# A change to a kernel

A Trainium2 kernel in raw Bass. Each change is traced through the code before it is run; then its result is given, and at the end why.

## The inputs

From the reference program:

~~~python
kernel_name = 'mk_seq_postln_d1_jaxref_r4_5dc73c'
_drawn_inputs = setup_inputs
def setup_inputs(seed: int=0):
    np.random.seed(seed)
    _w = jnp.asarray
    def _L0_attn_setup():
        import jax, jax.numpy as jnp
        import numpy as np
        B, L, D = (8, 1024, 256)
        key = jax.random.key(seed)
        k1, k2, k3, k4, k5 = jax.random.split(key, 5)
        s = 1.0 / np.sqrt(D)
        return {'x': jax.random.normal(k1, (B, L, D), dtype=jnp.float32), 'Wg': jax.random.uniform(k2, (1, D), dtype=jnp.float32, minval=-s, maxval=s), 'bg': jax.random.uniform(k3, (1,), dtype=jnp.float32, minval=-s, maxval=s), 'Wout': jax.random.uniform(k4, (D, D), dtype=jnp.float32, minval=-s, maxval=s), 'bout': jax.random.uniform(k5, (D,), dtype=jnp.float32, minval=-s, maxval=s)}
    _L0_attn_in = _L0_attn_setup()
    def _L0_ffn_setup():
        import jax, jax.numpy as jnp
        import numpy as np
        DIM = 256
        def _reference_tuple_inner(x, W_r, W_k, W_v, mu_r, mu_k):
            B, T, C = x.shape
            x_prev = jnp.concatenate([jnp.zeros((B, 1, C), x.dtype), x[:, :-1, :]], axis=1)
            xr = mu_r * x + (1.0 - mu_r) * x_prev
            xk = mu_k * x + (1.0 - mu_k) * x_prev
            r = jax.nn.sigmoid(jnp.einsum('btc,dc->btd', xr, W_r))
            k = jnp.einsum('btc,dc->btd', xk, W_k)
            k_act = jnp.square(jax.nn.relu(k))
            out = r * jnp.einsum('btc,dc->btd', k_act, W_v)
            new_state = x[:, -1, :]
            return (out, new_state)
        key = jax.random.key(seed)
        ks = jax.random.split(key, 6)
        B, T, C = (8, 512, DIM)
        x = jax.random.normal(ks[0], (B, T, C), dtype=jnp.float32)
        s = 1.0 / np.sqrt(C)
        W_r = jax.random.uniform(ks[1], (C, C), jnp.float32, -s, s)
        W_k = jax.random.uniform(ks[2], (C, C), jnp.float32, -s, s)
        W_v = jax.random.uniform(ks[3], (C, C), jnp.float32, -s, s)
        mu_r = jax.random.uniform(ks[4], (C,), jnp.float32)
        mu_k = jax.random.uniform(ks[5], (C,), jnp.float32)
        return {'x': x, 'W_r': W_r, 'W_k': W_k, 'W_v': W_v, 'mu_r': mu_r, 'mu_k': mu_k}
    _L0_ffn_in = _L0_ffn_setup()
    _d = {'L0_attn_x': _L0_attn_in['x'], 'L0_attn_Wg': _L0_attn_in['Wg'], 'L0_attn_bg': _L0_attn_in['bg'], 'L0_attn_Wout': _L0_attn_in['Wout'], 'L0_attn_bout': _L0_attn_in['bout'], 'L0_ffn_W_r': _L0_ffn_in['W_r'], 'L0_ffn_W_k': _L0_ffn_in['W_k'], 'L0_ffn_W_v': _L0_ffn_in['W_v'], 'L0_ffn_mu_r': _L0_ffn_in['mu_r'], 'L0_ffn_mu_k': _L0_ffn_in['mu_k']}
    _x0 = _d['L0_attn_x']
    _d['L0_attn_x'] = jax.random.normal(jax.random.fold_in(jax.random.key(seed), 1), (2, 2048, 256), dtype=_x0.dtype)
    del _x0
    return _d
def setup_inputs(seed=0):
    import zlib
    import numpy as np
    out = dict(_drawn_inputs(seed))
    spreads = {}
    factors = {'L0_ffn_W_r': 3.084, 'L0_ffn_mu_r': 6.452}
    for name, (base, spread) in spreads.items():
        noise = np.random.default_rng([zlib.crc32(name.encode()), seed]).standard_normal(out[name].shape)
        drawn = base * np.exp(spread * noise) if base else spread * noise
        out[name] = jnp.asarray(drawn.astype(out[name].dtype))
    for name, factor in factors.items():
        out[name] = (out[name] * factor).astype(out[name].dtype)
    return out
~~~

## The kernel

This version passes the check below.

~~~python
from contextlib import ExitStack
import concourse.bass as bass
from concourse import mybir
P = 128
GROUP = 512
TILES = GROUP // P
ALU = mybir.AluOpType
ACT = mybir.ActivationFunctionType
F32 = mybir.dt.float32
F32R = mybir.dt.float32r
EPS = 1e-5
LO_ROW = 32
WARM_UP = (10, 6, 12)
class Step:
    def __init__(self, j, b):
        self.j, self.b = j, b
    def after(self, n=1):
        return Step(self.j + (self.b + n) // 2, (self.b + n) % 2)
    def count(self, each=1, part=None):
        return (self.j * 2 + self.b) * each + (each if part is None else part)
def build(nc, x, Wg, bg, WoutT, bout, WrT, WkT, WvT, mus, out):
    B, T, C = x.shape
    HALVES = C // P
    STEPS = B * T // GROUP
    assert B == 2 and C == 2 * P and T % GROUP == 0 and STEPS >= 6
    x_steps = x.rearrange("b (j k p) c -> b j p k c", p=P, k=TILES)
    out_steps = out.rearrange("b (j k p) c -> b j p k c", p=P, k=TILES)
    def rows(w):
        return w.rearrange("(h p) n -> p h n", p=P)
    with ExitStack() as ctx:
        def sb(name, shape, dtype=F32):
            return ctx.enter_context(nc.sbuf_tensor(name, shape, dtype))
        def psum(name, shape):
            return ctx.enter_context(nc.psum_tensor(name, shape, F32))
        def sem(name):
            return ctx.enter_context(nc.semaphore(name))
        wout = sb("wout", [P, HALVES, C])
        wk = sb("wk", [P, HALVES, C])
        wr = sb("wr", [P, HALVES, C])
        wv = sb("wv", [P, HALVES, C])
        wg_rows = sb("wg_rows", [P, C])
        wout_hi = sb("wout_hi", [P, HALVES, C], F32R)
        wout_lo = sb("wout_lo", [P, HALVES, C], F32R)
        wk_hi = sb("wk_hi", [P, HALVES, C], F32R)
        wk_lo = sb("wk_lo", [P, HALVES, C], F32R)
        wv_hi = sb("wv_hi", [P, HALVES, C], F32R)
        wv_lo = sb("wv_lo", [P, HALVES, C], F32R)
        bout_row = sb("bout_row", [P, C])
        bout_parts = sb("bout_parts", [P, C], F32R)
        bout_hi = sb("bout_hi", [P, C], F32R)
        ones = sb("ones", [P, P], F32R)
        bg_col = sb("bg_col", [P, 1])
        mu = sb("mu", [P, 2, HALVES])
        one_minus_mu = sb("one_minus_mu", [P, 2, HALVES])
        ident = sb("ident", [P, P])
        minus_half = sb("minus_half", [P, TILES])
        minus_one = sb("minus_one", [P, TILES])
        eps = sb("eps", [P, TILES])
        settled_pool = sb("settled_pool", [P, 1])
        settled_dve = sb("settled_dve", [P, 1])
        x_tok = [sb(f"x_tok{b}", [P, TILES, C]) for b in range(2)]
        gated_x = [sb(f"gated_x{b}", [P, TILES, C]) for b in range(2)]
        gate = [sb(f"gate{b}", [P, 3, TILES]) for b in range(2)]
        decay = [sb(f"decay{b}", [P, GROUP]) for b in range(2)]
        hidden = [sb(f"hidden{b}", [P, HALVES, GROUP]) for b in range(2)]
        y_tok = [sb(f"y_tok{b}", [P, TILES, C]) for b in range(2)]
        shifted = [sb(f"shifted{b}", [P, 2, HALVES, GROUP + 1]) for b in range(2)]
        z2 = [sb(f"z2_{b}", [P, TILES, C]) for b in range(2)]
        out_last = sb("out_last", [P, TILES, C])
        out_tok = [sb(f"out_tok{b}", [P, TILES, C]) for b in range(2)]
        dot_terms = sb("dot_terms", [P, 2, TILES, C])
        z1 = sb("z1", [P, TILES, C])
        stats = sb("stats", [P, 2, TILES, 6])
        moments = sb("moments", [P, 2, TILES, 2])
        norm = sb("norm", [P, 2, 4, TILES])
        mixed = sb("mixed", [P, 2, HALVES, GROUP])
        mixed_hi = sb("mixed_hi", [P, HALVES, GROUP], F32R)
        mixed_lo = sb("mixed_lo", [P, HALVES, GROUP], F32R)
        hidden_hi = [sb(f"hidden_hi{b}", [P, HALVES, GROUP], F32R) for b in range(2)]
        hidden_lo = [sb(f"hidden_lo{b}", [P, HALVES, GROUP], F32R) for b in range(2)]
        relu_k = sb("relu_k", [P, HALVES, GROUP])
        k_act = sb("k_act", [P, HALVES, GROUP])
        k_hi = sb("k_hi", [P, HALVES, GROUP], F32R)
        k_lo = sb("k_lo", [P, HALVES, GROUP], F32R)
        r_gate = sb("r_gate", [P, TILES, C])
        rv = sb("rv", [P, TILES, C])
        pair_yT_r = [psum(f"pair_yT_r{h}", [P, GROUP]) for h in range(2)]
        pair_gx_attn = [psum(f"pair_gx_attn{h}", [P, GROUP]) for h in range(2)]
        pair_k_v = [psum(f"pair_k_v{h}", [P, GROUP]) for h in range(2)]
        decay_ps = [psum(f"decay_ps{b}", [P, GROUP]) for b in range(2)]
        s_x = [sem(f"s_x{b}") for b in range(2)]
        s_x_first = [sem(f"s_x_first{h}") for h in range(2)]
        s_gate_w = sem("s_gate_w")
        s_bout = sem("s_bout")
        s_wout = sem("s_wout")
        s_mu = sem("s_mu")
        s_wk = sem("s_wk")
        s_wr = sem("s_wr")
        s_wv = sem("s_wv")
        s_ident = sem("s_ident")
        s_const = sem("s_const")
        s_zeros = sem("s_zeros")
        s_omm = sem("s_omm")
        s_bias_zero = sem("s_bias_zero")
        s_bias_hi = sem("s_bias_hi")
        s_bias = sem("s_bias")
        s_wout_hi = sem("s_wout_hi")
        s_wout_lo = sem("s_wout_lo")
        s_wk_hi = sem("s_wk_hi")
        s_wk_lo = sem("s_wk_lo")
        s_wv_hi = sem("s_wv_hi")
        s_wv_lo = sem("s_wv_lo")
        s_dot = sem("s_dot")
        s_gate = sem("s_gate")
        s_one_minus = sem("s_one_minus")
        s_gx = sem("s_gx")
        s_decay_t = sem("s_decay_t")
        s_gx_t = sem("s_gx_t")
        s_decay = sem("s_decay")
        s_scan = sem("s_scan")
        s_hidden_hi = sem("s_hidden_hi")
        s_hidden_lo = sem("s_hidden_lo")
        s_attn = sem("s_attn")
        s_z1 = sem("s_z1")
        s_st1 = sem("s_st1")
        s_mom1 = sem("s_mom1")
        s_ln1 = sem("s_ln1")
        s_y = sem("s_y")
        s_yT = sem("s_yT")
        s_carry = sem("s_carry")
        s_shift = sem("s_shift")
        s_mix_k = sem("s_mix_k")
        s_mix_r = sem("s_mix_r")
        s_mixed_hi = sem("s_mixed_hi")
        s_mixed_lo = [sem(f"s_mixed_lo{h}") for h in range(2)]
        s_k = sem("s_k")
        s_relu = sem("s_relu")
        s_kact = sem("s_kact")
        s_k_hi = sem("s_k_hi")
        s_k_lo = sem("s_k_lo")
        s_r = sem("s_r")
        s_sig = sem("s_sig")
        s_v = sem("s_v")
        s_rv = sem("s_rv")
        s_z2 = sem("s_z2")
        s_st2 = sem("s_st2")
        s_mom2 = sem("s_mom2")
        s_ln2 = sem("s_ln2")
        s_out = sem("s_out")
        s_last_act = sem("s_last_act")
        s_last_dve = sem("s_last_dve")
        s_last_stored = [sem(f"s_last_stored{h}") for h in range(2)]
        s_stored = [sem(f"s_stored{b}") for b in range(2)]
        def starts(step, before):
            return isinstance(step.j, int) and 2 * step.j + step.b < before
        def all_steps(engine, body):
            body(Step(0, 0), STEPS - 1)
            with engine.Fori(0, STEPS // 2 - 2) as i:
                body(Step(i, 1), 3)
                body(Step(i, 1).after(1), 3)
            for n in range(STEPS - 3, STEPS):
                body(Step(n // 2, n % 2), STEPS - 1 - n)
        LAST = Step(STEPS // 2 - 1, 1)
        def y_banks(to_come):
            return pair_yT_r if to_come else pair_gx_attn
        def k_banks(to_come):
            return pair_k_v if to_come else pair_yT_r
        def r_banks(to_come):
            return pair_yT_r if to_come else pair_gx_attn
        def flat(t):
            return t[:, :, :].rearrange("p k c -> p (k c)")
        def pair(t, h):
            return t[:, 2 * h:2 * h + 2, :].rearrange("p k c -> p (k c)")
        block = ctx.enter_context(nc.Block())
        @block.sync
        def _(sp):
            def load(step):
                if not starts(step, 2):
                    sp.wait_ge(s_z1, step.after(-2).count(2))
                sp.dma_start(x_tok[step.b][:, :, :], x_steps[step.b, step.j]).then_inc(s_x[step.b], 16)
            def store(step):
                sp.wait_ge(s_out, step.count())
                sp.dma_start(out_steps[step.b, step.j], out_tok[step.b][:, :, :]).then_inc(s_stored[step.b], 16)
            def body(step, to_come):
                if to_come >= 3:
                    load(step.after(3))
                if not starts(step, 1):
                    store(step.after(-1))
            for b in range(2):
                sp.sem_inc(s_stored[b], 16)
            for h in range(2):
                sp.dma_start(x_tok[0][:, 2 * h:2 * h + 2, :], x_steps[0, 0][:, 2 * h:2 * h + 2, :]).then_inc(s_x_first[h], 16)
            sp.dma_start(wout[:, :, :], rows(WoutT)).then_inc(s_wout, 16)
            load(Step(0, 1))
            sp.dma_start(wk[:, :, :], rows(WkT)).then_inc(s_wk, 16)
            sp.dma_start(wv[:, :, :], rows(WvT)).then_inc(s_wv, 16)
            sp.dma_start(wr[:, :, :], rows(WrT)).then_inc(s_wr, 16)
            load(Step(1, 0))
            all_steps(sp, body)
            sp.wait_ge(s_last_dve, 1)
            sp.dma_start(out_steps[LAST.b, LAST.j][:, 2:4, :], out_last[:, 2:4, :]).then_inc(s_last_stored[1], 16)
            sp.wait_ge(s_stored[0], 16 * (STEPS // 2 + 1))
            sp.wait_ge(s_stored[1], 16 * (STEPS // 2))
            for h in range(2):
                sp.wait_ge(s_last_stored[h], 16)
        @block.gpsimd
        def _(pool):
            gp = nc.gpsimd
            gp.memset(ident[:, :], 0.0).then_inc(s_const, 1)
            pool.wait_ge(s_const, 1)
            gp.affine_select(out=ident[:, :], in_=ident[:, :], compare_op=ALU.not_equal, fill=1.0, base=0,
                             pattern=[[-1, P]], channel_multiplier=1).then_inc(s_ident, 1)
            for tile, value in ((minus_half, -0.5), (minus_one, -1.0), (eps, EPS)):
                gp.memset(tile[:, :], value).then_inc(s_const, 1)
            pool.wait_ge(s_const, 4)
            def split_mixed(step, h):
                pool.wait_ge(s_mixed_hi, step.count(2, h + 1))
                gp.tensor_tensor(mixed_lo[:, h, :], mixed[:, 0, h, :], mixed_hi[:, h, :].bitcast(F32),
                                 ALU.subtract).then_inc(s_mixed_lo[h], 1)
            def weight_low(w, w_hi, w_lo, s_high, s_low):
                pool.wait_ge(s_high, 1)
                gp.tensor_tensor(flat(w_lo), flat(w), flat(w_hi).bitcast(F32), ALU.subtract).then_inc(s_low, 1)
            def split_hidden(step):
                for h in range(HALVES):
                    pool.wait_ge(s_hidden_hi, step.count(2, h + 1))
                    gp.tensor_tensor(hidden_lo[step.b][:, h, :], hidden[step.b][:, h, :], hidden_hi[step.b][:, h, :].bitcast(F32),
                                     ALU.subtract).then_inc(s_hidden_lo, 1)
            def scale_and_offset(n, s_small, s_moments, step):
                pool.wait_ge(s_moments, step.count())
                gp.tensor_tensor(norm[:, n, 0, :], moments[:, n, :, 1], eps[:, :], ALU.add).then_inc(s_small, 1)
                gp.tensor_tensor(norm[:, n, 1, :], moments[:, n, :, 0], minus_one[:, :], ALU.mult).then_inc(s_small, 1)
                pool.wait_ge(s_small, step.count(4, 2))
                gp.tensor_tensor(norm[:, n, 2, :], norm[:, n, 0, :], minus_half[:, :], ALU.pow).then_inc(s_small, 1)
                pool.wait_ge(s_small, step.count(4, 3))
                gp.tensor_tensor(norm[:, n, 3, :], norm[:, n, 1, :], norm[:, n, 2, :], ALU.mult).then_inc(s_small, 1)
            def residual2(step):
                for h in range(2):
                    pool.wait_ge(s_rv, step.count(2, h + 1))
                    gp.tensor_tensor(pair(z2[step.b], h), pair(rv, h), pair(y_tok[step.b], h), ALU.add).then_inc(s_z2, 1)
            def norm2(step):
                if not starts(step, 2):
                    pool.wait_ge(s_stored[step.b], step.j * 16 + 16)
                pool.wait_ge(s_ln2, step.count(4, 4))
                gp.tensor_tensor(settled_pool[:, :], norm[:, 1, 3, 0:1], norm[:, 1, 2, 0:1], ALU.mult)
                for k in range(TILES):
                    last = gp.tensor_scalar(out_tok[step.b][:, k, :], z2[step.b][:, k, :], norm[:, 1, 2, k:k + 1],
                                            norm[:, 1, 3, k:k + 1], ALU.mult, ALU.add)
                last.then_inc(s_out, 1)
            def body(step, to_come):
                if to_come >= 1:
                    split_mixed(step, 0)
                if not starts(step, 1):
                    residual2(step.after(-1))
                if to_come >= 1:
                    scale_and_offset(0, s_ln1, s_mom1, step.after(1))
                if to_come >= 2:
                    split_hidden(step.after(2))
                if not starts(step, 1):
                    scale_and_offset(1, s_ln2, s_mom2, step.after(-1))
                    norm2(step.after(-1))
            weight_low(wout, wout_hi, wout_lo, s_wout_hi, s_wout_lo)
            weight_low(wk, wk_hi, wk_lo, s_wk_hi, s_wk_lo)
            weight_low(wv, wv_hi, wv_lo, s_wv_hi, s_wv_lo)
            scale_and_offset(0, s_ln1, s_mom1, Step(0, 0))
            all_steps(pool, body)
            scale_and_offset(1, s_ln2, s_mom2, LAST)
        @block.scalar
        def _(act):
            sc = nc.scalar
            sc.preload_act_table(ACT.Sigmoid)
            act.dma_start(wg_rows[:, :], Wg.to_broadcast([P, C])).then_inc(s_gate_w, 16)
            act.dma_start(bg_col[:, :], bg.rearrange("(a n) -> a n", a=1).to_broadcast([P, 1])).then_inc(s_gate_w, 16)
            for row in (0, LO_ROW):
                act.dma_start(bout_row[row:row + 1, :], bout.rearrange("(a n) -> a n", a=1)).then_inc(s_bout, 16)
            act.dma_start(mu[:, :, :], mus).then_inc(s_mu, 16)
            def gates(step):
                b = step.b
                act.wait_ge(s_dot, step.count(4))
                if not starts(step, 2):
                    act.wait_ge(s_decay_t, step.after(-2).count())
                    act.wait_ge(s_gx_t, step.after(-2).count(2))
                sc.activation(gate[b][:, 1, :], gate[b][:, 0, :], ACT.Sigmoid, bias=bg_col[:, 0:1]).then_inc(s_gate, 1)
                act.wait_ge(s_gate, step.count())
                sc.activation(gate[b][:, 2, :], gate[b][:, 1, :], ACT.Identity, scale=-1.0, bias=1.0).then_inc(s_one_minus, 1)
            def gated(step):
                b = step.b
                for k in range(TILES):
                    last = sc.activation(gated_x[b][:, k, :], x_tok[b][:, k, :], ACT.Copy, scale=gate[b][:, 1, k:k + 1])
                last.then_inc(s_gx, 1)
            def copy_decay(step):
                b = step.b
                act.wait_ge(s_decay_t, step.count())
                if not starts(step, 2):
                    act.wait_ge(s_scan, step.after(-2).count(2))
                sc.activation(decay[b][:, :], decay_ps[b][:, :], ACT.Copy).then_inc(s_decay, 1)
            def shift(step, banks):
                b = step.b
                w = shifted[b]
                if not starts(step, 2):
                    act.wait_ge(s_mix_r, step.after(-2).count(2))
                sc.activation(w[:, :, :, 0:1], w[:, :, :, GROUP:GROUP + 1], ACT.Copy).then_inc(s_carry, 1)
                act.wait_ge(s_carry, step.count())
                for h in range(HALVES):
                    act.wait_ge(s_yT, step.count(2, h + 1))
                    for n in range(2):
                        last = sc.activation(w[:, n, h, 1:GROUP + 1], banks[h][:, :], ACT.Copy,
                                             scale=one_minus_mu[:, n, h:h + 1])
                    last.then_inc(s_shift, 1)
            def mixed_high(step, h):
                act.wait_ge(s_mix_k, step.count(2, h + 1))
                sc.activation(mixed_hi[:, h, :], mixed[:, 0, h, :], ACT.Copy).then_inc(s_mixed_hi, 1)
            def weight_high(w, w_hi, s_loaded, s_high):
                act.wait_ge(s_loaded, 16)
                sc.activation(flat(w_hi), flat(w), ACT.Copy).then_inc(s_high, 1)
            def hidden_high(step):
                for h in range(HALVES):
                    act.wait_ge(s_scan, step.count(2, h + 1))
                    sc.activation(hidden_hi[step.b][:, h, :], hidden[step.b][:, h, :], ACT.Copy).then_inc(s_hidden_hi, 1)
            def norm1(step, tiles=range(TILES)):
                act.wait_ge(s_ln1, step.count(4))
                for k in tiles:
                    sc.activation(y_tok[step.b][:, k, :], z1[:, k, :], ACT.Identity, scale=norm[:, 0, 2, k:k + 1],
                                  bias=norm[:, 0, 3, k:k + 1]).then_inc(s_y, 1)
            def relu_squared(step, to_come):
                for h in range(HALVES):
                    act.wait_ge(s_k, step.count(2, h + 1))
                    sc.activation(relu_k[:, h, :], k_banks(to_come)[h][:, :], ACT.Relu).then_inc(s_relu, 1)
                if to_come >= 2:
                    copy_decay(step.after(2))
                for h in range(HALVES):
                    act.wait_ge(s_relu, step.count(2, h + 1))
                    sc.activation(k_act[:, h, :], relu_k[:, h, :], ACT.Square).then_inc(s_kact, 1)
                for h in range(HALVES):
                    act.wait_ge(s_kact, step.count(2, h + 1))
                    sc.activation(k_hi[:, h, :], k_act[:, h, :], ACT.Copy).then_inc(s_k_hi, 1)
            def r_sigmoid(step, banks, h):
                if banks is not pair_yT_r:
                    act.wait_ge(s_rv, step.after(-1).count(2))
                act.wait_ge(s_r, step.count(2, h + 1))
                sc.activation(pair(r_gate, h), banks[h][:, :], ACT.Sigmoid).then_inc(s_sig, 1)
            def body(step, to_come):
                shift(step, y_banks(to_come))
                mixed_high(step, 0)
                if to_come >= 2:
                    gates(step.after(2))
                mixed_high(step, 1)
                if to_come >= 2:
                    gated(step.after(2))
                relu_squared(step, to_come)
                if to_come == 1:
                    norm1(step.after(1), (0, 1))
                if to_come >= 2:
                    hidden_high(step.after(2))
                r_sigmoid(step, r_banks(to_come), 0)
                if to_come >= 2:
                    norm1(step.after(1))
                r_sigmoid(step, r_banks(to_come), 1)
            act.wait_ge(s_gate_w, 32)
            gates(Step(0, 0))
            weight_high(wout, wout_hi, s_wout, s_wout_hi)
            act.wait_ge(s_bout, 16 * 2)
            act.wait_ge(s_bias_zero, 2)
            sc.activation(bout_parts[0:1, :], bout_row[0:1, :], ACT.Copy).then_inc(s_bias, 1)
            sc.activation(bout_hi[LO_ROW:LO_ROW + 1, :], bout_row[LO_ROW:LO_ROW + 1, :], ACT.Copy).then_inc(s_bias_hi, 1)
            copy_decay(Step(0, 0))
            hidden_high(Step(0, 0))
            weight_high(wk, wk_hi, s_wk, s_wk_hi)
            weight_high(wv, wv_hi, s_wv, s_wv_hi)
            gates(Step(0, 1))
            gated(Step(0, 1))
            copy_decay(Step(0, 1))
            hidden_high(Step(0, 1))
            norm1(Step(0, 0), (0, 1))
            act.wait_ge(s_omm, 1)
            act.wait_ge(s_zeros, 4)
            all_steps(act, body)
            act.wait_ge(s_ln2, LAST.count(4))
            for k in (0, 1):
                last = sc.activation(out_last[:, k, :], z2[LAST.b][:, k, :], ACT.Identity,
                                     scale=norm[:, 1, 2, k:k + 1], bias=norm[:, 1, 3, k:k + 1])
            last.then_inc(s_last_act, 1)
            act.wait_ge(s_last_act, 1)
            act.dma_start(out_steps[LAST.b, LAST.j][:, 0:2, :], out_last[:, 0:2, :]).then_inc(s_last_stored[0], 16)
        @block.vector
        def _(dve):
            v = nc.vector
            def gate_dot(step, tiles=range(TILES)):
                b = step.b
                if not starts(step, 1):
                    dve.wait_ge(s_x[b], (step.j + b) * 16)
                if not starts(step, 2):
                    dve.wait_ge(s_gate, step.after(-2).count())
                for k in tiles:
                    if starts(step, 1) and k % 2 == 0:
                        dve.wait_ge(s_x_first[k // 2], 16)
                    v.tensor_tensor_reduce(out=dot_terms[:, b, k, :], in0=x_tok[b][:, k, :], in1=wg_rows[:, :],
                                           scale=1.0, scalar=0.0, op0=ALU.mult, op1=ALU.add,
                                           accum_out=gate[b][:, 0, k:k + 1]).then_inc(s_dot, 1)
            def scan(step):
                b = step.b
                dve.wait_ge(s_decay, step.count())
                if not starts(step, 2):
                    dve.wait_ge(s_scan, step.after(-2).count(2))
                    dve.wait_ge(s_hidden_hi, step.after(-2).count(2))
                    dve.wait_ge(s_hidden_lo, step.after(-2).count(2))
                for h in range(HALVES):
                    dve.wait_ge(s_gx_t, step.count(2, h + 1))
                    v.tensor_tensor_scan(hidden[b][:, h, :], decay[b][:, :], pair_gx_attn[h][:, :],
                                         hidden[b][:, h, GROUP - 1:GROUP], ALU.mult, ALU.add).then_inc(s_scan, 1)
            def residual2(step, h):
                dve.wait_ge(s_rv, step.count(2, h + 1))
                v.tensor_tensor(pair(z2[step.b], h), pair(rv, h), pair(y_tok[step.b], h), ALU.add).then_inc(s_z2, 1)
            def bn_stats(n, z, s_ready, s_st, step, h):
                dve.wait_ge(s_ready, step.count(2, h + 1))
                for k in (2 * h, 2 * h + 1):
                    last = v.bn_stats(stats[:, n, k, :], z[:, k, :])
                last.then_inc(s_st, 1)
            def bn_aggr(n, s_st, s_mom, step):
                dve.wait_ge(s_st, step.count(2))
                v.tensor_copy(settled_dve[:, :], stats[:, n, 0, 0:1])
                for k in range(TILES):
                    last = v.bn_aggr(moments[:, n, k, :], stats[:, n, k, :])
                last.then_inc(s_mom, 1)
            def tile_stats(n, z, s_ready, s_st, s_mom, step):
                for h in range(2):
                    bn_stats(n, z, s_ready, s_st, step, h)
                bn_aggr(n, s_st, s_mom, step)
            def residual1(step, h, banks=pair_gx_attn):
                dve.wait_ge(s_attn, step.count(2, h + 1))
                v.tensor_tensor(pair(z1, h), banks[h][:, :], pair(x_tok[step.b], h), ALU.add).then_inc(s_z1, 1)
            def split_k(step, h):
                dve.wait_ge(s_k_hi, step.count(2, h + 1))
                v.tensor_tensor(k_lo[:, h, :], k_act[:, h, :], k_hi[:, h, :].bitcast(F32), ALU.subtract).then_inc(s_k_lo, 1)
            def mix(step, banks, n, h):
                dve.wait_ge(s_shift, step.count(2, h + 1))
                v.scalar_tensor_tensor(out=mixed[:, n, h, :], in0=banks[h][:, :], scalar=mu[:, n, h:h + 1],
                                       in1=shifted[step.b][:, n, h, 0:GROUP], op0=ALU.mult,
                                       op1=ALU.add).then_inc((s_mix_k, s_mix_r)[n], 1)
            def split_mixed(step, h):
                dve.wait_ge(s_mixed_hi, step.count(2, h + 1))
                v.tensor_tensor(mixed_lo[:, h, :], mixed[:, 0, h, :], mixed_hi[:, h, :].bitcast(F32),
                                ALU.subtract).then_inc(s_mixed_lo[h], 1)
            def norm1(step, tiles):
                dve.wait_ge(s_ln1, step.count(4))
                for k in tiles:
                    v.tensor_scalar(y_tok[step.b][:, k, :], z1[:, k, :], norm[:, 0, 2, k:k + 1], norm[:, 0, 3, k:k + 1],
                                    ALU.mult, ALU.add).then_inc(s_y, 1)
            def gate_v(step, h):
                dve.wait_ge(s_v, step.count(2, h + 1))
                dve.wait_ge(s_sig, step.count(2, h + 1))
                v.tensor_tensor(pair(rv, h), pair_k_v[h][:, :], pair(r_gate, h), ALU.mult).then_inc(s_rv, 1)
            def split_hidden(step):
                b = step.b
                for h in range(HALVES):
                    dve.wait_ge(s_hidden_hi, step.count(2, h + 1))
                    v.tensor_tensor(hidden_lo[b][:, h, :], hidden[b][:, h, :], hidden_hi[b][:, h, :].bitcast(F32),
                                    ALU.subtract).then_inc(s_hidden_lo, 1)
            def body(step, to_come):
                last = to_come == 0
                if not last:
                    for h in range(HALVES):
                        for n in range(2):
                            mix(step, y_banks(to_come), n, h)
                    split_mixed(step, 1)
                    residual1(step.after(1), 0)
                    residual1(step.after(1), 1)
                    tile_stats(0, z1, s_z1, s_st1, s_mom1, step.after(1))
                if to_come >= 2:
                    scan(step.after(2))
                before = step.after(-1)
                if last:
                    bn_stats(1, z2[before.b], s_z2, s_st2, before, 0)
                split_k(step, 0)
                split_k(step, 1)
                if to_come == 1:
                    norm1(step.after(1), (2, 3))
                if last:
                    bn_stats(1, z2[before.b], s_z2, s_st2, before, 1)
                    bn_aggr(1, s_st2, s_mom2, before)
                elif not starts(step, 1):
                    tile_stats(1, z2[before.b], s_z2, s_st2, s_mom2, before)
                if to_come == 1:
                    gate_v(step, 0)
                    mix(step.after(1), y_banks(0), 0, 0)
                    mix(step.after(1), y_banks(0), 0, 1)
                    for h in range(HALVES):
                        split_mixed(step.after(1), h)
                    for h in range(HALVES):
                        mix(step.after(1), y_banks(0), 1, h)
                    gate_v(step, 1)
                elif not last:
                    for h in range(2):
                        gate_v(step, h)
                        if to_come >= 3:
                            gate_dot(step.after(3), (2 * h, 2 * h + 1))
            v.memset(bout_parts[:, :].bitcast(F32), 0.0).then_inc(s_bias_zero, 1)
            v.memset(ones[:, :].bitcast(F32), 1.0).then_inc(s_bias_zero, 1)
            for b in range(2):
                v.memset(hidden[b][:, :, GROUP - 1:GROUP], 0.0).then_inc(s_zeros, 1)
                v.memset(shifted[b][:, :, :, GROUP:GROUP + 1], 0.0).then_inc(s_zeros, 1)
            dve.wait_ge(s_gate_w, 32)
            gate_dot(Step(0, 0))
            dve.wait_ge(s_gate, 1)
            for k in range(TILES):
                last = v.tensor_scalar(gated_x[0][:, k, :], x_tok[0][:, k, :], gate[0][:, 1, k:k + 1], None, ALU.mult)
            last.then_inc(s_gx, 1)
            dve.wait_ge(s_bias_hi, 1)
            v.tensor_tensor(bout_parts[LO_ROW:LO_ROW + 1, :], bout_row[LO_ROW:LO_ROW + 1, :],
                            bout_hi[LO_ROW:LO_ROW + 1, :].bitcast(F32), ALU.subtract).then_inc(s_bias, 1)
            dve.wait_ge(s_zeros, 4)
            scan(Step(0, 0))
            split_hidden(Step(0, 0))
            gate_dot(Step(0, 1))
            dve.wait_ge(s_mu, 16)
            v.tensor_scalar(one_minus_mu[:, :, :], mu[:, :, :], -1.0, 1.0, ALU.mult, ALU.add).then_inc(s_omm, 1)
            for h in range(2):
                residual1(Step(0, 0), h, pair_k_v)
                bn_stats(0, z1, s_z1, s_st1, Step(0, 0), h)
            bn_aggr(0, s_st1, s_mom1, Step(0, 0))
            scan(Step(0, 1))
            norm1(Step(0, 0), (2, 3))
            split_hidden(Step(0, 1))
            gate_dot(Step(1, 0))
            all_steps(dve, body)
            gate_v(LAST, 0)
            residual2(LAST, 0)
            gate_v(LAST, 1)
            bn_stats(1, z2[LAST.b], s_z2, s_st2, LAST, 0)
            residual2(LAST, 1)
            bn_stats(1, z2[LAST.b], s_z2, s_st2, LAST, 1)
            dve.wait_ge(s_ln2, LAST.after(-1).count(4, 2))
            bn_aggr(1, s_st2, s_mom2, LAST)
            dve.wait_ge(s_ln2, LAST.count(4))
            for k in (2, 3):
                last = v.tensor_scalar(out_last[:, k, :], z2[LAST.b][:, k, :], norm[:, 1, 2, k:k + 1],
                                       norm[:, 1, 3, k:k + 1], ALU.mult, ALU.add)
            last.then_inc(s_last_dve, 1)
        @block.tensor
        def _(pe):
            t = nc.tensor
            def transpose_gated(step):
                b = step.b
                pe.wait_ge(s_one_minus, step.count())
                if not starts(step, 2):
                    pe.wait_ge(s_decay, step.after(-2).count())
                for k in range(TILES):
                    last = t.transpose(decay_ps[b][:, k * P:(k + 1) * P],
                                       gate[b][:, 2, k:k + 1].to_broadcast([P, P]), ident[:, :])
                last.then_inc(s_decay_t, 1)
                pe.wait_ge(s_gx, step.count())
                if not starts(step, 2):
                    pe.wait_ge(s_z1, step.after(-1).count(2))
                if not starts(step, 1) and starts(step, 2):
                    pe.wait_ge(s_scan, 2)
                for h in range(HALVES):
                    for k in range(TILES):
                        last = t.transpose(pair_gx_attn[h][:, k * P:(k + 1) * P],
                                           gated_x[b][:, k, h * P:(h + 1) * P], ident[:, :])
                    last.then_inc(s_gx_t, 1)
            def token_product(banks, lhs, w, s_done):
                for h in range(2):
                    for k in (2 * h, 2 * h + 1):
                        for c in range(HALVES):
                            last = t.matmul(banks[h][:, (k % 2) * C:(k % 2 + 1) * C], lhs[:, c, k * P:(k + 1) * P],
                                            w[:, c, :], start=(c == 0), stop=(c == HALVES - 1))
                    last.then_inc(s_done, 1)
            def split_token_product(banks, halves, x_hi, x_lo, w_hi, w_lo, s_lo, lo_count, s_done, bias=False):
                for h in halves:
                    for k in (2 * h, 2 * h + 1):
                        columns = banks[h][:, (k % 2) * C:(k % 2 + 1) * C]
                        if bias:
                            t.matmul(columns, ones[:, :], bout_parts[:, :], start=True, stop=False)
                        for n, (x_part, w_part, c) in enumerate(
                                [(x, w, c) for x, w in ((x_hi, w_lo), (x_hi, w_hi), (x_lo, w_hi)) for c in range(HALVES)]):
                            if k == 0 and n == 2 * HALVES:
                                pe.wait_ge(s_lo, lo_count)
                            last = t.matmul(columns, x_part[:, c, k * P:(k + 1) * P], w_part[:, c, :],
                                            start=(n == 0 and not bias), stop=(n == 3 * HALVES - 1))
                    last.then_inc(s_done, 1)
            def attn(step, banks=pair_gx_attn):
                pe.wait_ge(s_hidden_hi, step.count(2))
                split_token_product(banks, range(2), hidden_hi[step.b], hidden_lo[step.b], wout_hi, wout_lo,
                                    s_hidden_lo, step.count(2), s_attn, bias=True)
            def transpose_y(step, banks):
                pe.wait_ge(s_y, step.count(4))
                for h in range(HALVES):
                    if banks is pair_yT_r and not starts(step, 1):
                        pe.wait_ge(s_sig, step.after(-1).count(2, h + 1))
                    for k in range(TILES):
                        last = t.transpose(banks[h][:, k * P:(k + 1) * P],
                                           y_tok[step.b][:, k, h * P:(h + 1) * P], ident[:, :])
                    last.then_inc(s_yT, 1)
            def k_product(step, banks):
                if starts(step, 1):
                    pe.wait_ge(s_wk_hi, 1)
                    pe.wait_ge(s_wk_lo, 1)
                elif banks is pair_yT_r:
                    pe.wait_ge(s_sig, step.after(-1).count(2))
                else:
                    pe.wait_ge(s_rv, step.after(-1).count(2))
                for c in range(HALVES):
                    pe.wait_ge(s_mixed_hi, step.count(2, c + 1))
                    for h in range(HALVES):
                        for w_part in (wk_lo, wk_hi):
                            t.matmul(banks[h][:, :], w_part[:, c, h * P:(h + 1) * P], mixed_hi[:, c, :],
                                     start=(c == 0 and w_part is wk_lo), stop=False)
                for c in range(HALVES):
                    pe.wait_ge(s_mixed_lo[c], step.count())
                for h in range(HALVES):
                    for c in range(HALVES):
                        last = t.matmul(banks[h][:, :], wk_hi[:, c, h * P:(h + 1) * P], mixed_lo[:, c, :],
                                        start=False, stop=(c == HALVES - 1))
                    last.then_inc(s_k, 1)
            def r_product(step, banks):
                if starts(step, 1):
                    pe.wait_ge(s_wr, 16)
                pe.wait_ge(s_mix_r, step.count(2))
                token_product(banks, mixed[:, 1], wr, s_r)
            def v_product(step, last, halves=range(2)):
                if starts(step, 1):
                    pe.wait_ge(s_wv_hi, 1)
                    pe.wait_ge(s_wv_lo, 1)
                if last:
                    pe.wait_ge(s_rv, step.after(-1).count(2))
                pe.wait_ge(s_k_hi, step.count(2))
                split_token_product(pair_k_v, halves, k_hi, k_lo, wv_hi, wv_lo, s_k_lo, step.count(2), s_v)
            def body(step, to_come):
                if to_come >= 1:
                    transpose_y(step, pair_yT_r)
                    attn(step.after(1))
                k_product(step, k_banks(to_come))
                if to_come >= 2:
                    transpose_gated(step.after(2))
                r_product(step, r_banks(to_come))
                if to_come == 1:
                    v_product(step, False, (0,))
                    transpose_y(step.after(1), y_banks(0))
                    v_product(step, False, (1,))
                else:
                    v_product(step, to_come == 0)
            def keep_warm(n):
                for _ in range(n):
                    t.matmul(pair_yT_r[0][:, 0:P], ident[:, :], ident[:, :], start=True, stop=True)
            pe.wait_ge(s_ident, 1)
            keep_warm(WARM_UP[0])
            transpose_gated(Step(0, 0))
            keep_warm(WARM_UP[1])
            pe.wait_ge(s_wout_hi, 1)
            pe.wait_ge(s_wout_lo, 1)
            pe.wait_ge(s_bias, 2)
            attn(Step(0, 0), pair_k_v)
            transpose_gated(Step(0, 1))
            keep_warm(WARM_UP[2])
            all_steps(pe, body)
def kernel(L0_attn_x, L0_attn_Wg, L0_attn_bg, L0_attn_Wout, L0_attn_bout, L0_ffn_W_r, L0_ffn_W_k, L0_ffn_W_v,
           L0_ffn_mu_r, L0_ffn_mu_k):
    import numpy as np
    import concourse.bacc as bacc
    from concourse.bass_utils import run_bass_kernel_spmd
    nc = bacc.Bacc("TRN2", target_bir_lowering=False, num_devices=1)
    arrays = {
        "x": L0_attn_x, "Wg": L0_attn_Wg, "bg": L0_attn_bg, "WoutT": np.transpose(L0_attn_Wout), "bout": L0_attn_bout,
        "WrT": np.transpose(L0_ffn_W_r), "WkT": np.transpose(L0_ffn_W_k), "WvT": np.transpose(L0_ffn_W_v),
        "mus": np.transpose(np.stack([L0_ffn_mu_k, L0_ffn_mu_r]).reshape(2, -1, P), (2, 0, 1)),
    }
    arrays = {n: np.ascontiguousarray(a) for n, a in arrays.items()}
    ins = [nc.dram_tensor(n, a.shape, mybir.dt.from_np(a.dtype), kind="ExternalInput").ap() for n, a in arrays.items()]
    out = nc.dram_tensor("out", arrays["x"].shape, F32, kind="ExternalOutput").ap()
    build(nc, *ins, out)
    ran = run_bass_kernel_spmd(nc, [arrays], core_ids=[0])
    return ran.results[0]["out"]
~~~

## The check

Each version is built for the chip and then run in the instruction-level simulator with its race detector on. The run must end, and the outputs must be finite and agree with the reference within bounds. A version can fail by a data race, a semaphore race, a deadlock, NaN or inf, wrong values, a read of memory that it has not written, or a refusal by the build. The simulator fills memory that was never written with NaN and refuses most reads of bytes that still belong to an earlier tile.

## Change 1, to the kernel above

~~~diff
--- before.py
+++ after.py
@@ -47,7 +47,6 @@
         wv_lo = sb("wv_lo", [P, HALVES, C], F32R)
         bout_row = sb("bout_row", [P, C])
         bout_parts = sb("bout_parts", [P, C], F32R)
-        bout_hi = sb("bout_hi", [P, C], F32R)
         ones = sb("ones", [P, P], F32R)
         bg_col = sb("bg_col", [P, 1])
         mu = sb("mu", [P, 2, HALVES])
@@ -102,8 +101,8 @@
         s_zeros = sem("s_zeros")
         s_omm = sem("s_omm")
         s_bias_zero = sem("s_bias_zero")
-        s_bias_hi = sem("s_bias_hi")
         s_bias = sem("s_bias")
+        s_ones = sem("s_ones")
         s_wout_hi = sem("s_wout_hi")
         s_wout_lo = sem("s_wout_lo")
         s_wk_hi = sem("s_wk_hi")
@@ -147,6 +146,10 @@
         s_mom2 = sem("s_mom2")
         s_ln2 = sem("s_ln2")
         s_out = sem("s_out")
+        s_first_gate = [sem("s_first_gate"), s_gate]
+        s_first_one_minus = [sem("s_first_one_minus"), s_one_minus]
+        s_first_decay_t = [sem("s_first_decay_t"), s_decay_t]
+        s_first_decay = [sem("s_first_decay"), s_decay]
         s_last_act = sem("s_last_act")
         s_last_dve = sem("s_last_dve")
         s_last_stored = [sem(f"s_last_stored{h}") for h in range(2)]
@@ -167,6 +170,8 @@
             return pair_k_v if to_come else pair_yT_r
         def r_banks(to_come):
             return pair_yT_r if to_come else pair_gx_attn
+        def half_tokens(part):
+            return slice(part * GROUP // 2, (part + 1) * GROUP // 2)
         def flat(t):
             return t[:, :, :].rearrange("p k c -> p (k c)")
         def pair(t, h):
@@ -270,6 +275,7 @@
             sc.preload_act_table(ACT.Sigmoid)
             act.dma_start(wg_rows[:, :], Wg.to_broadcast([P, C])).then_inc(s_gate_w, 16)
             act.dma_start(bg_col[:, :], bg.rearrange("(a n) -> a n", a=1).to_broadcast([P, 1])).then_inc(s_gate_w, 16)
+            act.wait_ge(s_bias_zero, 1)
             for row in (0, LO_ROW):
                 act.dma_start(bout_row[row:row + 1, :], bout.rearrange("(a n) -> a n", a=1)).then_inc(s_bout, 16)
             act.dma_start(mu[:, :, :], mus).then_inc(s_mu, 16)
@@ -355,15 +361,31 @@
                 if to_come >= 2:
                     norm1(step.after(1))
                 r_sigmoid(step, r_banks(to_come), 1)
+            def first_gates(part):
+                act.wait_ge(s_dot, 2 * (part + 1))
+                tiles = slice(2 * part, 2 * part + 2)
+                sc.activation(gate[0][:, 1, tiles], gate[0][:, 0, tiles], ACT.Sigmoid, bias=bg_col[:, 0:1]).then_inc(s_first_gate[part], 1)
+                act.wait_ge(s_first_gate[part], 1)
+                sc.activation(gate[0][:, 2, tiles], gate[0][:, 1, tiles], ACT.Identity, scale=-1.0,
+                              bias=1.0).then_inc(s_first_one_minus[part], 1)
+            def first_copy_decay(part):
+                act.wait_ge(s_first_decay_t[part], 1)
+                sc.activation(decay[0][:, half_tokens(part)], decay_ps[part][:, half_tokens(part)],
+                              ACT.Copy).then_inc(s_first_decay[part], 1)
+            def first_hidden_high(part):
+                act.wait_ge(s_scan, part + 1)
+                sc.activation(hidden_hi[0][:, :, half_tokens(part)], hidden[0][:, :, half_tokens(part)],
+                              ACT.Copy).then_inc(s_hidden_hi, 1)
             act.wait_ge(s_gate_w, 32)
-            gates(Step(0, 0))
+            first_gates(0)
+            first_gates(1)
+            act.wait_ge(s_bout, 16 * 2)
+            sc.activation(bout_parts[:, :], bout_row[:, :], ACT.Copy).then_inc(s_bias, 1)
+            first_copy_decay(0)
             weight_high(wout, wout_hi, s_wout, s_wout_hi)
-            act.wait_ge(s_bout, 16 * 2)
-            act.wait_ge(s_bias_zero, 2)
-            sc.activation(bout_parts[0:1, :], bout_row[0:1, :], ACT.Copy).then_inc(s_bias, 1)
-            sc.activation(bout_hi[LO_ROW:LO_ROW + 1, :], bout_row[LO_ROW:LO_ROW + 1, :], ACT.Copy).then_inc(s_bias_hi, 1)
-            copy_decay(Step(0, 0))
-            hidden_high(Step(0, 0))
+            first_copy_decay(1)
+            first_hidden_high(0)
+            first_hidden_high(1)
             weight_high(wk, wk_hi, s_wk, s_wk_hi)
             weight_high(wv, wv_hi, s_wv, s_wv_hi)
             gates(Step(0, 1))
@@ -493,23 +515,41 @@
                         gate_v(step, h)
                         if to_come >= 3:
                             gate_dot(step.after(3), (2 * h, 2 * h + 1))
-            v.memset(bout_parts[:, :].bitcast(F32), 0.0).then_inc(s_bias_zero, 1)
-            v.memset(ones[:, :].bitcast(F32), 1.0).then_inc(s_bias_zero, 1)
+            v.memset(bout_row[:, :], 0.0).then_inc(s_bias_zero, 1)
+            v.memset(ones[:, :].bitcast(F32), 1.0).then_inc(s_ones, 1)
             for b in range(2):
                 v.memset(hidden[b][:, :, GROUP - 1:GROUP], 0.0).then_inc(s_zeros, 1)
                 v.memset(shifted[b][:, :, :, GROUP:GROUP + 1], 0.0).then_inc(s_zeros, 1)
             dve.wait_ge(s_gate_w, 32)
-            gate_dot(Step(0, 0))
-            dve.wait_ge(s_gate, 1)
-            for k in range(TILES):
-                last = v.tensor_scalar(gated_x[0][:, k, :], x_tok[0][:, k, :], gate[0][:, 1, k:k + 1], None, ALU.mult)
-            last.then_inc(s_gx, 1)
-            dve.wait_ge(s_bias_hi, 1)
-            v.tensor_tensor(bout_parts[LO_ROW:LO_ROW + 1, :], bout_row[LO_ROW:LO_ROW + 1, :],
-                            bout_hi[LO_ROW:LO_ROW + 1, :].bitcast(F32), ALU.subtract).then_inc(s_bias, 1)
+            for part in range(2):
+                gate_dot(Step(0, 0), (2 * part, 2 * part + 1))
+            for part in range(2):
+                dve.wait_ge(s_first_gate[part], 1)
+                for k in (2 * part, 2 * part + 1):
+                    v.tensor_scalar(gated_x[0][:, k, :], x_tok[0][:, k, :], gate[0][:, 1, k:k + 1], None,
+                                    ALU.mult).then_inc(s_gx, 1)
             dve.wait_ge(s_zeros, 4)
-            scan(Step(0, 0))
-            split_hidden(Step(0, 0))
+            for part in range(2):
+                tokens = half_tokens(part)
+                dve.wait_ge(s_first_decay[part], 1)
+                dve.wait_ge(s_gx_t, part + 1)
+                if part == 1:
+                    dve.wait_ge(s_scan, 1)
+                for h in range(HALVES):
+                    last = v.tensor_tensor_scan(hidden[0][:, h, tokens], decay[0][:, tokens],
+                                                pair_gx_attn[part][:, half_tokens(h)],
+                                                hidden[0][:, h, (tokens.start - 1) % GROUP:(tokens.start - 1) % GROUP + 1],
+                                                ALU.mult, ALU.add)
+                last.then_inc(s_scan, 1)
+            dve.wait_ge(s_bias, 1)
+            low = slice(LO_ROW, LO_ROW + 1)
+            v.tensor_tensor(bout_parts[low, :], bout_row[low, :], bout_parts[low, :].bitcast(F32),
+                            ALU.subtract).then_inc(s_bias, 1)
+            for part in range(2):
+                tokens = half_tokens(part)
+                dve.wait_ge(s_hidden_hi, part + 1)
+                v.tensor_tensor(hidden_lo[0][:, :, tokens], hidden[0][:, :, tokens], hidden_hi[0][:, :, tokens].bitcast(F32),
+                                ALU.subtract).then_inc(s_hidden_lo, 1)
             gate_dot(Step(0, 1))
             dve.wait_ge(s_mu, 16)
             v.tensor_scalar(one_minus_mu[:, :, :], mu[:, :, :], -1.0, 1.0, ALU.mult, ALU.add).then_inc(s_omm, 1)
@@ -543,6 +583,8 @@
                 pe.wait_ge(s_one_minus, step.count())
                 if not starts(step, 2):
                     pe.wait_ge(s_decay, step.after(-2).count())
+                if not starts(step, 1) and starts(step, 2):
+                    pe.wait_ge(s_decay, 1)
                 for k in range(TILES):
                     last = t.transpose(decay_ps[b][:, k * P:(k + 1) * P],
                                        gate[b][:, 2, k:k + 1].to_broadcast([P, P]), ident[:, :])
@@ -557,6 +599,18 @@
                         last = t.transpose(pair_gx_attn[h][:, k * P:(k + 1) * P],
                                            gated_x[b][:, k, h * P:(h + 1) * P], ident[:, :])
                     last.then_inc(s_gx_t, 1)
+            def first_transpose_gated(part):
+                pe.wait_ge(s_first_one_minus[part], 1)
+                for k in (2 * part, 2 * part + 1):
+                    last = t.transpose(decay_ps[part][:, k * P:(k + 1) * P],
+                                       gate[0][:, 2, k:k + 1].to_broadcast([P, P]), ident[:, :])
+                last.then_inc(s_first_decay_t[part], 1)
+                pe.wait_ge(s_gx, 2 * (part + 1))
+                for h in range(HALVES):
+                    for k in range(2):
+                        last = t.transpose(pair_gx_attn[part][:, (2 * h + k) * P:(2 * h + k + 1) * P],
+                                           gated_x[0][:, 2 * part + k, h * P:(h + 1) * P], ident[:, :])
+                last.then_inc(s_gx_t, 1)
             def token_product(banks, lhs, w, s_done):
                 for h in range(2):
                     for k in (2 * h, 2 * h + 1):
@@ -572,7 +626,7 @@
                             t.matmul(columns, ones[:, :], bout_parts[:, :], start=True, stop=False)
                         for n, (x_part, w_part, c) in enumerate(
                                 [(x, w, c) for x, w in ((x_hi, w_lo), (x_hi, w_hi), (x_lo, w_hi)) for c in range(HALVES)]):
-                            if k == 0 and n == 2 * HALVES:
+                            if k == 2 * h and n == 2 * HALVES:
                                 pe.wait_ge(s_lo, lo_count)
                             last = t.matmul(columns, x_part[:, c, k * P:(k + 1) * P], w_part[:, c, :],
                                             start=(n == 0 and not bias), stop=(n == 3 * HALVES - 1))
@@ -581,6 +635,10 @@
                 pe.wait_ge(s_hidden_hi, step.count(2))
                 split_token_product(banks, range(2), hidden_hi[step.b], hidden_lo[step.b], wout_hi, wout_lo,
                                     s_hidden_lo, step.count(2), s_attn, bias=True)
+            def first_attn(part):
+                pe.wait_ge(s_hidden_hi, part + 1)
+                split_token_product(pair_k_v, (part,), hidden_hi[0], hidden_lo[0], wout_hi, wout_lo,
+                                    s_hidden_lo, part + 1, s_attn, bias=True)
             def transpose_y(step, banks):
                 pe.wait_ge(s_y, step.count(4))
                 for h in range(HALVES):
@@ -643,12 +701,15 @@
                     t.matmul(pair_yT_r[0][:, 0:P], ident[:, :], ident[:, :], start=True, stop=True)
             pe.wait_ge(s_ident, 1)
             keep_warm(WARM_UP[0])
-            transpose_gated(Step(0, 0))
+            first_transpose_gated(0)
+            first_transpose_gated(1)
             keep_warm(WARM_UP[1])
             pe.wait_ge(s_wout_hi, 1)
             pe.wait_ge(s_wout_lo, 1)
+            pe.wait_ge(s_ones, 1)
             pe.wait_ge(s_bias, 2)
-            attn(Step(0, 0), pair_k_v)
+            first_attn(0)
+            first_attn(1)
             transpose_gated(Step(0, 1))
             keep_warm(WARM_UP[2])
             all_steps(pe, body)
~~~

### Trace

1. Hunks in order.
 - `bout_hi` and `s_bias_hi` go; `s_ones` arrives.
 - `s_first_gate`, `s_first_one_minus`, `s_first_decay_t` and `s_first_decay` are pairs: a new semaphore for part 0, the old running one for part 1.
 - `half_tokens(part)` gives 0:256 or 256:512.
 - ACT: the `bout_row` DMAs wait on `s_bias_zero`; `first_gates`, `first_copy_decay` and `first_hidden_high` replace the step (0,0) calls; one activation fills `bout_parts`.
 - DVE: the memset goes to `bout_row`; dots, gated products (`s_gx`), scans, bias low part and hidden low part run by halves.
 - PE: an `s_decay >= 1` wait for step (0,1); new `first_transpose_gated` and `first_attn`; `k == 0` becomes `k == 2 * h`; `s_ones` is awaited.

2. Bias. Is all of `bout_row` written before the [128, 256] ACT copy? DVE zeroes it and increments `s_bias_zero`; ACT waits for 1 before the two row DMAs, then for `s_bout` 32. Every row is written. DVE then waits `s_bias >= 1` and overwrites row 32 with `bout_row - bout_parts`, leaving the high part in row 0 and the low part in row 32. PE waits `s_bias >= 2`, one increment per engine, and `s_ones >= 1`. The removed `s_bias_hi` wait is replaced by the `s_bias` wait. The operands of the subtract all start on partition 32, so no quadrants are mixed.

3. Part counters. Do the running semaphores still stand at the old values after step (0,0)?
 - `s_gate`, `s_one_minus`, `s_decay_t`, `s_decay`: part 1 alone increments them, so 1 each, as `step.count()` expects.
 - `s_dot`: four increments, with waits at 2 and 4; step (0,1) waits for 8.
 - `s_scan`, `s_hidden_hi`, `s_hidden_lo`, `s_gx_t`: one per part, 2 in all, matching `count(2)`.
 - `s_attn`: one per `first_attn`, 2.
 - `s_gx`: the new DVE loop has `.then_inc(s_gx, 1)` on each `v.tensor_scalar`, two tiles in each of two parts, so 4. Formerly only `last.then_inc(s_gx, 1)` ran, giving 1. This needs following.

4. Consumers of `s_gx`. `first_transpose_gated` waits `2 * (part + 1)`, that is 2 and 4, which suits step (0,0). The general `transpose_gated` retains `pe.wait_ge(s_gx, step.count())`; that line lies between hunks and is untouched. For `Step(0, 1)`, `count()` = (0*2+1)*1+1 = 2. The producer of `gated_x[1]` is ACT's `gated(Step(0, 1))`, whose one increment takes `s_gx` from 4 to 5. So the wait for 2 is already met by DVE's writes of `gated_x[0]`.

5. Does another wait order PE's read of `gated_x[1]` behind ACT's write?
 - ACT order: `gates(Step(0, 1))`, then `gated(Step(0, 1))`, then `copy_decay(Step(0, 1))`.
 - PE in `transpose_gated(Step(0, 1))` waits `s_one_minus >= 2`. The second increment is on the Identity activation of `gates`, before any `gated` activation.
 - `s_decay >= 1` comes from `first_copy_decay(1)`, earlier still.
 - `s_scan >= 2` comes from the first step's DVE scans, also earlier.
 - The four `decay_ps[1]` transposes read only `gate[1]` and `ident`.
 Nothing PE has observed follows the four `gated_x[1]` activations. The first transpose, of `gated_x[1][:, 0, 0:128]`, is unordered with ACT's first write of that tile.

6. Could timing hide it? After the Identity, ACT runs four [128, 256] copies with a pointer scale; by the Trainium skill's page on ScalarE activation LUTs each costs about 0.3 µs plus 0.83 ns per element, roughly 0.5 µs. PE needs four 128-column transposes and then reads all four tiles of half 0. PE probably overtakes ACT, and these bytes have no earlier writer, so the values could be unwritten fill. Whatever the timing, the pair lacks an order.

7. Does the lag persist? For `Step(1, 0)` the wait is 3 while four DVE increments already stand; for a loop step n (counted from 0) the wait is n+1 while n+4 is the value that step's own ACT increment gives. At the wait, at least n+1 is already present, so the gate never holds. All waits are met, so this is no deadlock.

8. Is it also a semaphore race? DVE's four increments precede ACT's fifth: ACT passed `first_hidden_high(1)` on `s_scan >= 2`, and those scans follow both `s_gx` loops and the PE waits, through `s_gx_t`. Increments and first-step waits are therefore ordered. The later wait for 2 has its value settled by DVE, which leaves the data access as the fault.

9. First-step PSUM and scans. Part 0 uses `decay_ps[0]` and `pair_gx_attn[0]`, part 1 uses the other banks, so ACT and DVE reads of part 0 meet PE writes in different banks. Step (0,1) rewrites `decay_ps[1]` only after `s_decay >= 1`, following the part 1 copy. In `pair_gx_attn[part]` PE places half h at columns 256h to 256h+255, exactly `half_tokens(h)`. The initial column is 511 (zeroed, `s_zeros >= 4`) for part 0 and 255 for part 1, behind `s_scan >= 1`.

10. `k == 2 * h`: `attn` now waits at k=0 and k=2 for the same full count, harmless; `first_attn(1)` gets its wait for 2. For deadlock: PE's `s_bias` 2 needs the DVE scans, which need `first_copy_decay(1)` after the `wout` copy, which depends only on DMA. No cycle appears.

11. Weighing. The prologue up to `first_attn(1)` traces clean. The first fault is at `transpose_gated(Step(0, 1))`: PE reads `gated_x[1]` while ACT writes it, with the `s_gx >= 2` wait satisfied by four step (0,0) increments. That missing order exists on every schedule; reading unwritten fill, with NaN after it, is its likely companion on this timing. The forecast is a data race.

Verdict before the run: it fails with a data race (chance of passing: 3 in 100).

### Result

The version failed with a data race.

~~~text
RaceCondition: Single-core race (core 0)
READ(gated_x1) without proper synchronization with prior op WRITE(gated_x1) which is Activation instruction #20, but this READ is only synchronized with Activation instructions through #19.
Prior Instruction I-435 : ACT Activation out=[dt.float32@gated_x1_set:[[1024, 128], [1, 256]]] in=[dt.float32@x_tok1_set:[[1024, 128], [1, 256]], 0, dt.float32@gate1_set+4:[[12, 128], [1, 1]], 0] func=ActivationFunctionType.Copy 
Current Instruction I-1357 :  PE Matmult wait:S[s_scan]>=2 out=[dt.float32@pair_gx_attn0_set:[[512, 128], [1, 128]]] in=[dt.float32@ident_set:[[128, 128], [1, 128]], dt.float32@gated_x1_set:[[1024, 128], [1, 128]]] start_tensor_calc=True stop_tensor_calc=True is_transpose=True tile_size=(128, 128) tile_position=(0, 0) 
  Fil
~~~

## Trying a fix

Steps 4 and 5 found this: Activation #20 is the first `gated(Step(0, 1))` write of `gated_x1`; PE's I-1357 is ordered only through #19. A repair must return `s_gx` to one increment for step (0,0), with a separate part 0 semaphore preserving the halves.

~~~diff
--- before.py
+++ after.py
@@ -151,4 +151,5 @@
         s_first_decay_t = [sem("s_first_decay_t"), s_decay_t]
         s_first_decay = [sem("s_first_decay"), s_decay]
+        s_first_gx = [sem("s_first_gx"), s_gx]
         s_last_act = sem("s_last_act")
         s_last_dve = sem("s_last_dve")
@@ -527,6 +528,7 @@
                 dve.wait_ge(s_first_gate[part], 1)
                 for k in (2 * part, 2 * part + 1):
-                    v.tensor_scalar(gated_x[0][:, k, :], x_tok[0][:, k, :], gate[0][:, 1, k:k + 1], None,
-                                    ALU.mult).then_inc(s_gx, 1)
+                    last = v.tensor_scalar(gated_x[0][:, k, :], x_tok[0][:, k, :], gate[0][:, 1, k:k + 1], None,
+                                           ALU.mult)
+                last.then_inc(s_first_gx[part], 1)
             dve.wait_ge(s_zeros, 4)
             for part in range(2):
@@ -606,5 +608,5 @@
                                        gate[0][:, 2, k:k + 1].to_broadcast([P, P]), ident[:, :])
                 last.then_inc(s_first_decay_t[part], 1)
-                pe.wait_ge(s_gx, 2 * (part + 1))
+                pe.wait_ge(s_first_gx[part], 1)
                 for h in range(HALVES):
                     for k in range(2):
~~~

Part 1 leaves `s_gx` at 1, so the wait for 2 in `transpose_gated(Step(0, 1))` needs ACT's increment after all four writes, and later counts line up again. Both first-step waits are for 1 and have matching producers. One semaphore is added. The remaining risk is a fault that the race hid, perhaps in the split scans or the bias copy; their counts and column ranges trace clean. Chance of passing: 90 in 100.

The patched version passed the check.

The run confirms the split `s_first_gx` with the rest of the change in place; the patched version was not run on a chip. It cures the fault and adds no more order than needed: the first step keeps its halves. "A repair must return `s_gx` to one increment" is too strong, since the wait in `transpose_gated` could instead become `step.count() + 3`. No hunk was tested alone, so none is proven separately.

## Why change 1 failed

A wait for at least a count orders a read behind a write only if that count cannot be reached without an increment that comes after the write. Before the change, `last.then_inc(s_gx, 1)` gave one increment per step, so `step.count()` in `transpose_gated` could not be met early. The rule comes from the code's count; the Trainium skill's architecture overview says engines run in parallel and synchronize only through semaphores, so a chip could also transpose bytes that ACT has not yet written; not run.

The trace in hindsight. The forecast before the run of change 1 was right, and steps 3 to 5 decided it. The counts there agree on a recount, as do the n+1 and n+4 of step 7. Step 1 wrongly lists the bias low part among the work that runs by halves: it is one `v.tensor_tensor` over the whole row, which has no bearing on the fault. Step 6's "roughly 0.5 µs" per activation matches 0.28 plus 0.833 times 256 ns, about 0.49 µs; whether PE overtakes ACT on the later tiles remains an estimate that the message does not settle. The patched version keeps the change's other hunks, so the bias, scan, PSUM bank and `k == 2 * h` doubts pass the check there together, though no run tested them one by one.

To carry over. When a producer is split so that a running semaphore gets more increments per step, recompute every later wait on it, including those in unchanged functions whose `count()` assumes one increment per step.
